# Two blocks of cross-attention, each followed by a routed mixture of experts

A Trainium2 kernel in raw Bass, and a series of changes to it. Each change is traced through the code, then its result is given.

The kernel runs two blocks in one program: each attends from 1024 tokens to 77 context rows per batch, then routes tokens to eight experts and adds the results to the residual. Five engine streams are written by hand, and only counting semaphores order them. Attention goes through 16 units of four heads and 256 tokens; PE writes scores, transposed maxima and products into the eight PSUM banks, while ACT and DVE read them back into SBUF. The lists `PE_QUERIES`, `ACT_QUERIES` and `DVE_QUERIES` fix the turn at which each engine issues each query step. Expert rows travel through the DRAM buffers `sent` and `back`, with the row transfers loaded by SP and returned by indirect DMAs from gpsimd.

## The inputs

The reference program's inputs, by name, type and shape:

~~~text
x: float32 [2, 512, 128]
ctx_1024: float32 [2, 77, 128]
L0_xattn_Wqkv: float32 [384, 128]
L0_xattn_Wout: float32 [128, 128]
L0_xattn_b_out: float32 [128]
L0_xattn_Wgate: float32 [128, 128]
L0_xattn_b_gate: float32 [128]
L0_xattn_gamma: float32 [128]
L0_xattn_beta: float32 [128]
L0_ffn_Wg: float32 [128, 8]
L0_ffn_bg: float32 [8]
L0_ffn_W1: float32 [8, 128, 512]
L0_ffn_b1: float32 [8, 512]
L0_ffn_W2: float32 [8, 512, 128]
L0_ffn_b2: float32 [8, 128]
L1_xattn_W_Q: float32 [128, 128]
L1_xattn_b_Q: float32 [128]
L1_xattn_W_K: float32 [128, 128]
L1_xattn_b_K: float32 [128]
L1_xattn_W_V: float32 [128, 128]
L1_xattn_b_V: float32 [128]
L1_xattn_W_O: float32 [128, 128]
L1_xattn_b_O: float32 [128]
L1_ffn_router_w: float32 [8, 128]
L1_ffn_w1: float32 [8, 128, 512]
L1_ffn_w2: float32 [8, 512, 128]
~~~

## The kernel

This version passes the check below. Parts that the changes do not touch are left out, as marked.

~~~python
import numpy as np
import concourse.bass as bass
from concourse import mybir
from contextlib import ExitStack
B, T, D = 2, 512, 128
KV = 77
H, DH = 16, 8
P = 128
TILES = B * T // P
TB = T // P
KP = KV + 1
Q4 = 4
BN = 128
NEAR = P * BN // T + 2
LOW = 64
ST = 3 * H // Q4 * DH
GT = 2
GROUPS = TILES // GT
GQ = GT * P
UG = H // Q4
UNITS = UG * GROUPS
AHEAD = 2
RING = 4
E, K2 = 8, 2
FF = 512
FC = FF // P
SLOT = 384
SC = SLOT // P
PIECE = 2
PIECES = E // PIECE
RAWS = 3
NSLOT = E * SLOT
NPAIR = B * T * K2
ROW = D + 1
CAP_D = int(1.25 * B * T * K2 / E) + 1
EPS = 1e-5
SCALE = DH ** -0.5
GATE_DIV = float(np.float32(1.0) / np.float32(1.0 + 1e-6))
WARM_START = 13
WARM_SUM = 12
WARM_TAIL = [0, 2]
WARM_ROWS = [3, 3]
C_COS, C_SIN, C_MASK = 0, T, 2 * T
C_IOTA = C_MASK + Q4
C_PAIR = C_IOTA + E
C_BROW = C_PAIR + TILES * K2
C_BCOL = C_BROW + TB * KP
C_END = C_BCOL + TB * P
R_BOUT, R_BGATE, R_BO, R_BV, R_BG, R_B2 = 0, D, 2 * D, 3 * D, 4 * D, 4 * D + E
R_END = R_B2 + E * D
V_GAMMA, V_BETA, V_BOUT, V_BQ, V_BK, V_B1 = 0, 1, 2, 3, 4, 5
V_END = V_B1 + E * FC
W_FIRST = 5
W_NAMES = ["q0", "q0p", "k0", "k0p", "v0", "out0", "gate0", "q1", "k1", "v1", "o1"]
PE_STEPS = [dict(gate3=5, project=4, gate=7, turn=9, logits=10, ranks=11, next_context=8, next_parts=10,
                 next_keys=11, turn3=7, logits3=9, ranks3=10),
            dict(project=4, turn=7, logits=7, ranks=9)]
DVE_STEPS = [dict(attended=5, projected3=6, residual3=7, hidden3=9, projected=8, residual=9, hidden=10,
                  choose=12, slots=13, next_context=11, next_parts=13, next_keys=14, choose3=11, slots3=12),
             dict(attended=5, residual=7, hidden=8, choose=10, slots=11)]
ACT_STEPS = [dict(projected3=4, tanh3=5, projected=5, tanh=7, copies=8, turned=9),
             dict(copies=9, turned=7)]
POOL_STEPS = [dict(deviation=10, residual=12, send=15),
              dict(deviation=5, residual=7, send=10)]
PE_QUERIES = [[(-1, "tokens", 0), (-1, "queries", 0), (-1, "keys", 0), (-1, "tokens", 1), (-1, "tokens", 2),
               (-1, "queries", 1), (-1, "stack", 0), (-1, "queries", 2), (-1, "tokens", 3), (-1, "stack", 1),
               (0, "queries", 3), (1, "stack", 2), (3, "stack", 3)],
              [(-1, "tokens", 0), (-1, "queries", 0), (-1, "tokens", 1), (-1, "tokens", 2), (-1, "queries", 1),
               (-1, "stack", 0), (-1, "tokens", 3), (-1, "queries", 2), (-1, "stack", 1), (0, "queries", 3),
               (1, "stack", 2), (3, "stack", 3)]]
ACT_QUERIES = [[(-1, "tokens", 0), (-1, "keys", 0), (-1, "tokens", 1), (-1, "high", 0), (-1, "tokens", 2),
                (-1, "high", 1), (-1, "stack", 0), (-1, "tokens", 3), (-1, "high", 2), (-1, "stack", 1),
                (0, "high", 3), (1, "stack", 2), (2, "stack", 3)],
               [(-1, "tokens", 0), (-1, "keys", 0), (-1, "high", 0), (-1, "tokens", 1), (-1, "high", 1),
                (-1, "tokens", 2), (-1, "stack", 0), (-1, "tokens", 3), (-1, "high", 2), (-1, "stack", 1),
                (1, "high", 3), (1, "stack", 2), (2, "stack", 3)]]
DVE_QUERIES = [[(-1, "rotated", 0), (-1, "keys", 0), (-1, "rotated", 1), (-1, "stack", 0), (-1, "rotated", 2),
                (-1, "bias", 0), (-1, "stack", 1), (0, "rotated", 3), (1, "stack", 2), (2, "stack", 3),
                (3, "keys", 1)],
               [(-1, "sum", 0), (-1, "sum", 1), (-1, "norm", 0), (-1, "sum", 2), (-1, "norm", 1),
                (-1, "sum", 3), (-1, "norm", 2), (-1, "norm", 3), (-1, "low", 0), (-1, "low", 1),
                (-1, "stack", 0), (-1, "low", 2), (-1, "stack", 1), (1, "low", 3), (1, "stack", 2),
                (2, "stack", 3)]]
WEIGHT_TURNS = [[6, 7, 8, 9], [3, 4, 5, 6]]
def at_turn(queries, turn):
    return [(name, g) for when, name, g in queries if when == turn]
def due(steps, u):
    for name, delay in steps.items():
# ... lines 89 to 98 left out
    def weights(out):
        inv = BN / out
        at = (np.arange(out) + 0.5) * inv - 0.5
        w = np.maximum(0.0, 1.0 - np.abs(at[None, :] - np.arange(BN)[:, None]) / max(inv, 1.0))
        return w / w.sum(axis=0, keepdims=True)
# ... lines 104 to 128 left out
def two_block_kernel(nc, x, ctx, consts, sq, cols, rows, wg, wr, w1b, w2b, w1d, w2d, out):
    F32, BF16, U32 = mybir.dt.float32, mybir.dt.bfloat16, mybir.dt.uint32
    F32R = mybir.dt.float32r
    ALU = mybir.AluOpType
    ACT = mybir.ActivationFunctionType
    AX = mybir.AxisListType
    with ExitStack() as stack:
        def sb(name, shape, dt=F32):
            return stack.enter_context(nc.sbuf_tensor(name, shape, dt))
        def sem(name):
            return stack.enter_context(nc.semaphore(name))
        sent = [nc.dram_tensor(f"sent{m}", (NSLOT, ROW), F32, kind="Internal").ap() for m in range(2)]
        back = [nc.dram_tensor(f"back{m}", (NPAIR, D), F32, kind="Internal").ap() for m in range(2)]
# ... lines 142 to 177 left out
        khi = sb("khi", [P, B, KP], F32R)
        klo = sb("klo", [P, B, KP], F32R)
        krep = sb("krep", [ST, UG, B * KP])
        qst = sb("qst", [P, UG, B * T], F32R)
        kst = sb("kst", [P, B, H, KP], F32R)
        vpad = sb("vpad", [KV, B, H, 32])
        onepad = sb("onepad", [KV, 4, 32])
        peak = sb("peak", [P, 2, GT, Q4], F32R)
        probT = sb("probT", [P, RING, Q4, GQ])
        bkey = sb("bkey", [P, TB, KP], F32R)
        btok = sb("btok", [P, TB, P], F32R)
        spare = sb("spare", [1, 4])
        one = sb("one", [1, P])
        attT = sb("attT", [P, B, T])
# ... lines 192 to 216 left out
        got = xe[:].rearrange("p e c d -> p (e c d)")[:, 0:TILES * K2 * D]\
            .rearrange("p (t k d) -> p t k d", t=TILES, k=K2)
        raw = hT[:].rearrange("p a f s -> p (a f s)").rearrange("p (n e f) -> p n e f", e=PIECE, f=FF)
        most = sb("most", [P, 1])
        mostu = sb("mostu", [P, 1], U32)
        wover = sb("wover", [P, TILES, E])
        overh = hT[:].rearrange("p a f s -> p (a f s)")[:, 0:FC * T].rearrange("p (f t) -> p f t", f=FC)
        ps = stack.enter_context(nc.psum_tensor("ps", [P, 8, 512], F32))
        BS, BK, BND, BMX, BY, BR = 0, 2, 4, 5, 6, 7
        STACK_BANKS = [BS, BK, BY, BY]
        def tokens_bank(g):
            return (BR, BND)[g % 2]
        def queries_bank(g):
            return (BY, BMX, BY, BND)[g]
        def weight(name):
            return sqw[:, W_NAMES.index(name), :]
        s_ctx = sem("ctx_loaded")
        s_x = [sem(f"x_loaded{b}") for b in range(B)]
        s_sq = sem("square_weights_loaded")
        s_cst = sem("constants_loaded")
# ... lines 237 to 319 left out
        CAP = [SLOT, CAP_D]
        EVEN = [c + c % 2 for c in CAP]
        def place(u):
            g, j = divmod(u, UG)
            return g // (GROUPS // B), GQ * g, j
        def stacked(g, i):
            return (qst[0:ST, 2 * i:2 * i + 2, GQ * g:GQ * g + GQ],
                    ps[0:ST, STACK_BANKS[g] + i, :].rearrange("p (j t) -> p j t", j=2))
        def chunk_rows(cap, c):
            return min(P, cap - P * c)
        def overflows(eng):
            eng.wait_ge(s_most, 1)
            return eng.If(eng.value_load(mostu[0:1, 0:1], min_val=0, max_val=B * T) > SLOT)
        block = stack.enter_context(nc.Block())
        @block.sync
        def _(sp):
            xt = x.rearrange("b (t p) d -> p (b t) d", p=P)
            sp.dma_start(ctxs[:], ctx.rearrange("b k d -> k b d")).then_inc(s_ctx, 16)
            for b in range(B):
                sp.dma_start(xres[:, TB * b:TB * b + TB, :], xt[:, TB * b:TB * b + TB, :]).then_inc(s_x[b], 16)
            square = sq.rearrange("p (n d) -> p n d", d=D)
            sp.dma_start(sqw[:, 0:W_FIRST, :], square[:, 0:W_FIRST, :]).then_inc(s_sq, 16)
            sp.dma_start(sqw[:, W_FIRST:, :], square[:, W_FIRST:, :]).then_inc(s_rows, 16)
            sp.dma_start(row[:], rows.broadcast_to([P, R_END])).then_inc(s_rows, 16)
            sp.dma_start(router[:, 0, :], wg).then_inc(s_rows, 16)
            sp.dma_start(router[:, 1, :], wr).then_inc(s_rows, 16)
            def blanks(m):
                for e in range(E):
                    sp.dma_start(sent[m][e * SLOT:(e + 1) * SLOT, :].rearrange("(c p) d -> p c d", p=P),
                                 blank[:]).then_inc(s_blank[m], 16)
                for n in range(TILES):
                    sp.dma_start(back[m][n * GQ:(n + 1) * GQ, :].rearrange("(c p) d -> p c d", p=P),
                                 blank[:, 0:K2, 0:D]).then_inc(s_blank[m], 16)
            def first_weights(m, k):
                if k >= RAWS:
                    sp.wait_ge(s_w1lo[m], k - RAWS + 1)
                w = (w1b, w1d)[m].rearrange("p (n e f) -> p n e f", e=PIECE, f=FF)
                sp.dma_start(raw[:, k % RAWS], w[:, k]).then_inc(s_w1[k], 16)
            sp.wait_ge(s_set, 2)
            blanks(0)
            for k in range(RAWS):
                first_weights(0, k)
            sp.dma_start(w2[:], w2b.rearrange("p (e c d) -> p e c d", e=E, c=FC)).then_inc(s_w2[0], 16)
            blanks(1)
            for k in range(RAWS, PIECES):
                first_weights(0, k)
            for m in range(2):
                sp.wait_ge(s_sent[m], 16 * NPAIR // P)
                for e in range(E):
                    if m == 1:
                        sp.wait_ge(s_pair[0], e + 1)
                        sp.wait_ge(s_xT[0], e + 1)
                    sp.dma_start(xe[:, e, :, :], sent[m][e * SLOT:(e + 1) * SLOT, :]
                                 .rearrange("(c p) d -> p c d", p=P)).then_inc(s_xe[e], 16)
                sp.wait_ge(s_back[m], 16 * E * SC)
                for g in range(GROUPS):
                    if m == 1:
                        sp.wait_ge(s_sum[0], GT * (g + 1))
                    sp.dma_start(got[:, GT * g:GT * g + GT, :, :],
                                 back[m][g * GQ * K2:(g + 1) * GQ * K2, :].rearrange("(t p k) d -> p t k d", p=P, k=K2))\
                      .then_inc(s_got[g], 16)
                if m == 0:
                    sp.wait_ge(s_down[0], E)
                    sp.wait_ge(s_sum[0], 1)
                    for k in range(RAWS):
                        first_weights(1, k)
                    sp.dma_start(w2[:], w2d.rearrange("p (e c d) -> p e c d", e=E, c=FC)).then_inc(s_w2[1], 16)
                    for k in range(RAWS, PIECES):
                        first_weights(1, k)
            ot = out.rearrange("b (t p) d -> p (b t) d", p=P)
            for g in range(GROUPS):
                sp.wait_ge(s_sum[1], GT * (g + 1))
                sp.dma_start(ot[:, GT * g:GT * g + GT, :], xres[:, GT * g:GT * g + GT, :]).then_inc(s_out, 16)
            sp.wait_ge(s_out, 16 * GROUPS)
        @block.gpsimd
        def _(pool):
# ... lines 396 to 399 left out
            pool.memset(ones[:], 1.0).then_inc(s_iset, 1)
            pool.memset(onepad[:], 0.0).then_inc(s_iset, 1)
            pool.memset(vpad[:], 0.0).then_inc(s_iset, 1)
            pool.memset(one[:], 1.0).then_inc(s_iset, 1)
            pool.memset(sel[:].bitcast(F32), 0.0).then_inc(s_iset, 1)
            pool.memset(blank[:, :, 0:D], 0.0).then_inc(s_set, 1)
            pool.memset(blank[:, :, D:ROW], float(NPAIR)).then_inc(s_set, 1)
            pool.wait_ge(s_iset, 8)
            pool.affine_select(out=square, in_=square, compare_op=ALU.not_equal, fill=1.0, base=0,
                               pattern=[[-1, P]], channel_multiplier=1).then_inc(s_iset, 1)
            pool.wait_ge(s_iset, 9)
            pool.tensor_copy(identr[:], square).then_inc(s_set, 1)
            step = [0]
            def link(ins):
                step[0] += 1
                ins.then_inc(s_pool, 1)
                pool.wait_ge(s_pool, step[0])
            count = [0]
            def deviations(var, parts=P):
                count[0] += 1
                pool.wait_ge(s_var, count[0])
                link(pool.tensor_scalar_add(vare[0:parts, var], mv[0:parts, var, 1], EPS))
                pool.tensor_tensor(rstd[0:parts, var], vare[0:parts, var], power[0:parts, var],
                                   ALU.pow).then_inc(s_rstd, 1)
            def of_batch(b):
                return slice(TB * b, TB * b + TB)
            def of_group(g):
                return slice(GT * g, GT * g + GT)
# ... lines 428 to 437 left out
            def residual(g):
                pool.wait_ge(s_hid[1], g + 1)
                pool.tensor_tensor(base[:, of_group(g), :], xres[:, of_group(g), :], hidk[:, of_group(g), 0, 0:D],
                                   ALU.add).then_inc(s_base, 1)
            def low_weights(m, k):
                pool.wait_ge(s_w1hi[m], k + 1)
                w = slice(PIECE * k, PIECE * k + PIECE)
                pool.tensor_tensor(w1lo[:, w, :], raw[:, k % RAWS], w1hi[:, w, :].bitcast(F32), ALU.subtract)\
                    .then_inc(s_w1lo[m], 1)
# ... lines 447 to 458 left out
            def give_back(m):
                for e in range(E):
                    pool.wait_ge(s_xe[e], 16 * (m + 1))
                    if m == 1:
                        pool.wait_ge(s_back[0], 16 * E * SC)
                    pool.tensor_copy(pairu[:, e, :], xe[:, e, :, D]).then_inc(s_pair[m], 1)
                for e in range(E):
                    pool.wait_ge(s_pair[m], e + 1)
                    pool.wait_ge(s_ye[m], e + 1)
                    for c in range(SC):
                        n = chunk_rows(CAP[m], c)
                        pool.indirect_dma_start(
                            back[m], bass.IndirectOffsetOnAxis(ap=pairu[0:n, e, c:c + 1], axis=0),
                            ye[0:n, e, c, :], None, bounds_check=NPAIR - 1, oob_is_err=False).then_inc(s_back[m], 16)
            def rotary_sum(g):
                pool.wait_ge(s_rope, g + 1)
                q = q32[:, g % 2, :]
                pool.tensor_tensor(q, q, ropeb[:, g % 2, :], ALU.add).then_inc(s_qsum, 1)
            def low_queries(g):
                pool.wait_ge(s_qhi, g + 1)
                if g >= 2:
                    pool.wait_ge(s_qrep, g - 1)
                pool.tensor_tensor(qlo[:, g % 2, :], q32[:, g % 2, :], qhi[:, g % 2, :].bitcast(F32), ALU.subtract)\
                    .then_inc(s_qlo, 1)
            deviations(slice(0, B), KV)
            for b in range(B):
                deviations(of_batch(b))
            pool.affine_select(out=tri[:], in_=tri[:], compare_op=ALU.is_gt, fill=0.0, base=0,
                               pattern=[[1, P]], channel_multiplier=-1).then_inc(s_set, 1)
            for j in range(4):
                pool.memset(onepad[:, j, DH * j:DH * j + DH], 1.0).then_inc(s_set, 1)
            pool.wait_ge(s_set, 3)
            blocks = ident.rearrange("p (j c) -> p j c", j=UG)
            n = ST // 3
            pool.tensor_copy(sel[:, 0, :, 0:n], blocks).then_inc(s_set, 1)
            pool.tensor_copy(sel[:, 1, :, n:2 * n], blocks).then_inc(s_set, 1)
            pool.tensor_copy(sel[:, 0, :, 2 * n:3 * n], blocks).then_inc(s_set, 1)
            for b in range(B):
                deviations(of_batch(b))
# ... lines 498 to 519 left out
        def _(act):
# ... lines 521 to 528 left out
            def high_weights(m, k):
                act.wait_ge(s_w1[k], 16 * (m + 1))
                act.copy(w1hi[:, PIECE * k:PIECE * k + PIECE, :], raw[:, k % RAWS]).then_inc(s_w1hi[m], 1)
            def load_table(func, n):
                act.activation(spare[0:1, n:n + 1], one[0:1, 0:1], func)
            def maxima(a, u):
                b, at, j = place(u)
                act.wait_ge(s_pkT[a], u + 1)
                act.copy(qst[ST:ST + Q4, j, at:at + GQ], ps[0:Q4, BMX, GQ * (u % 2):GQ * (u % 2) + GQ])\
                   .then_inc(s_pkTsb[a], 1)
            def attention(a, u):
                if u == 0:
                    maxima(a, 0)
                g, rest = divmod(u - AHEAD - 1, UG)
                if rest == UG - 1 and 0 <= g < GROUPS:
                    act.wait_ge(s_pv[a], UG * (g + 1))
                    if g >= 1:
                        act.wait_ge(s_att[a], g)
                    act.copy(numden, ps[:, BND, :].rearrange("p (i t) -> p i t", i=2)).then_inc(s_nd[a], 1)
                if u < UNITS:
                    act.wait_ge(s_st[a], u + 1)
                    if u >= RING:
                        act.wait_ge(s_pv[a], u - RING + 1)
                    act.activation(probT[0:KV, u % RING].rearrange("p (i q) t -> p i (q t)", i=2),
                                   ps[0:KV, BK:BK + 2, :], ACT.Exp).then_inc(s_exp[a], 1)
                if u + 1 < UNITS:
                    maxima(a, u + 1)
            def tanh(a, g):
                act.wait_ge(s_z, g + 1)
                act.activation(norm[:, GT * g:GT * g + GT, :], ps[:, BY, 0:GQ].rearrange("p (t d) -> p t d", t=GT),
                               ACT.Tanh, scale=0.5).then_inc(s_tanh, 1)
            def projected(a, g):
                act.wait_ge(s_yz, g + 1)
                act.activation(yT, ps[:, BY, 0:GQ], ACT.Identity, bias=col[:, V_BOUT:V_BOUT + 1]).then_inc(s_yT, 1)
            def copies(m, g):
                act.wait_ge(s_hid[m], g + 1)
                s = slice(GT * g, GT * g + GT)
                act.copy(hidk[:, s, 1, 0:D], hidk[:, s, 0, 0:D]).then_inc(s_hidk[m], 1)
            def turned(m, g):
                act.wait_ge(s_hTp[m], g + 1)
                b, at = divmod(g, GROUPS // B)
                act.copy(inT[:, b, GQ * at:GQ * at + GQ], ps[:, BR, 0:GQ]).then_inc(s_hTsb[m], 1)
            def weights(m):
                act.wait_ge(s_dif[m], GROUPS)
                act.activation(wexp[:], wdif[:], ACT.Exp).then_inc(s_wexp[m], 1)
            steps = dict(projected=projected, tanh=tanh, copies=copies, turned=turned)
            def experts(m):
                act.wait_ge(s_w1lo[m], PIECES)
                for e in range(E):
                    for f in range(FC):
                        n = FC * e + f
                        act.wait_ge(s_up[m], n + 1)
                        if e >= 2:
                            act.wait_ge(s_down[m], e - 1)
                        bias = col[:, V_B1 + n:V_B1 + n + 1] if m == 0 else 0.0
                        act.activation(hT[:, e % 2, f, 0:CAP[m]], ps[:, 2 + n % 4, 0:CAP[m]], ACT.Silu,
                                       bias=bias).then_inc(s_silu[m], 1)
            def keys_out(a):
                act.wait_ge(s_krep, a + 1)
                rep = ps[0:ST, BND:BND + 2, :].rearrange("p i (j c) -> p (i j) c", j=2)
                act.copy(krep[:], rep[:, :, 0:B * KP]).then_inc(s_krepsb, 1)
            def attention_input(a, g):
                act.wait_ge(s_inTp, GROUPS * a + g + 1)
                b, at = divmod(g, GROUPS // B)
                dst = inT[:, b, GQ * at:GQ * at + GQ]
                if a == 0:
                    act.activation(dst, ps[:, tokens_bank(g), 0:GQ], ACT.Identity, scale=col[:, V_GAMMA:V_GAMMA + 1],
                                   bias=col[:, V_BETA:V_BETA + 1]).then_inc(s_inT, 1)
                else:
                    act.copy(dst, ps[:, tokens_bank(g), 0:GQ]).then_inc(s_inT, 1)
            def high_queries(a, g):
                if g >= 2:
                    act.wait_ge(s_qrep, GROUPS * a + g - 1)
                if a == 0:
                    act.wait_ge(s_qsum, g + 1)
                    act.copy(qhi[:, g % 2, :], q32[:, g % 2, :]).then_inc(s_qhi, 1)
                else:
                    act.wait_ge(s_q, GROUPS + g + 1)
                    act.activation(qhi[:, g % 2, :], ps[:, queries_bank(g), 0:GQ], ACT.Identity,
                                   bias=col[:, V_BQ:V_BQ + 1]).then_inc(s_qhi, 1)
            def stack_half(a, g):
                act.wait_ge(s_qrep, GROUPS * a + g + 1)
                act.copy(*stacked(g, 0)).then_inc(s_qstA, 1)
            def query_steps(a, turn):
                for name, g in at_turn(ACT_QUERIES[a], turn):
                    if name == "tokens":
                        attention_input(a, g)
                    elif name == "high":
                        high_queries(a, g)
                    elif name == "stack":
                        stack_half(a, g)
                    elif a == 0:
                        keys_out(0)
            for a in range(2):
                if a == 1:
                    load_table(ACT.Exp, 3)
                query_steps(a, -1)
                if a == 0:
                    load_table(ACT.Exp, 2)
                for u in range(UNITS + max(ACT_STEPS[a].values())):
                    query_steps(a, u)
                    attention(a, u)
                    if u in WEIGHT_TURNS[a]:
                        high_weights(a, WEIGHT_TURNS[a].index(u))
                    for name, g in due(ACT_STEPS[a], u):
# ... lines 634 to 652 left out
        def _(dve):
            order = {s_dve: 0, s_oorder: 0}
            def link(ins, on=s_dve):
                order[on] += 1
                ins.then_inc(on, 1)
                dve.wait_ge(on, order[on])
            def variances(src, n, at, parts=P):
                for k in range(n):
                    last = dve.bn_stats(stats[0:parts, at + k, :], src[:, k, :])
# ... lines 662 to 665 left out
            group = [0]
            def normed(dst, src, n, at, parts=P):
                group[0] += 1
                dve.wait_ge(s_rstd, group[0])
# ... lines 670 to 673 left out
            def attention(a, u):
                if u < UNITS:
                    dve.wait_ge(s_sc[a], u + 1)
                    s = ps[:, BS:BS + 2, 0:Q4 * KP].rearrange("p i (q k) -> p i q k", q=Q4)[:, :, :, 0:KV]
                    dve.tensor_reduce(peak[:, u % 2], s, AX.X, ALU.max, negate=True).then_inc(s_peak[a], 1)
            def rows_of(g):
                return slice(GT * g, GT * g + GT)
            def attended(a, g):
                dve.wait_ge(s_nd[a], g + 1)
                b, at = divmod(g, GROUPS // B)
                link(dve.reciprocal(rden, numden[:, 1]))
                dve.tensor_tensor(attT[:, b, GQ * at:GQ * at + GQ], numden[:, 0], rden, ALU.mult)\
                   .then_inc(s_att[a], 1)
# ... lines 687 to 710 left out
            def hidden(m, g):
                if m == 1 and g == 0:
                    dve.wait_ge(s_sent[0], 16 * NPAIR // P)
                normed(hidk[:, rows_of(g), 0, 0:D], xres[:, rows_of(g), :], GT, GT * g).then_inc(s_hid[m], 1)
# ... lines 715 to 785 left out
            def next_context(m, g):
                if g == GROUPS - 1:
                    dve.wait_ge(s_ctxT, 2)
                    dve.tensor_copy(kinT[:], ps[:, BS, 0:B * KV].rearrange("p (b k) -> p b k", b=B)).then_inc(s_kin, 1)
            def next_parts(m, g):
                if g == GROUPS - 1:
                    keys_and_values(1)
            def next_keys(m, g):
                if g == GROUPS - 1:
                    for b in range(B):
                        stack_keys(1, b)
# ... lines 797 to 814 left out
            def stack_half(a, g):
                dve.wait_ge(s_qrep, GROUPS * a + g + 1)
                dve.tensor_copy(*stacked(g, 1)).then_inc(s_qstD, 1)
            def experts(m):
                def rows(e):
                    dve.wait_ge(s_xT[m], e + 1)
                    if e >= 2:
                        dve.wait_ge(s_up[m], FC * (e - 1))
                    x = ps[:, e % 2, 0:EVEN[m]]
                    dve.tensor_copy(xhi[:, e % 2, 0:EVEN[m]], x).then_inc(s_xhi[m], 1)
                    dve.wait_ge(s_xhi[m], e + 1)
                    dve.tensor_tensor(xlo[:, e % 2, 0:EVEN[m]], x, xhi[:, e % 2, 0:EVEN[m]].bitcast(F32), ALU.subtract)\
                       .then_inc(s_xTsb[m], 1)
                def outputs(e):
                    dve.wait_ge(s_down[m], e + 1)
                    if m == 1 and e == 0:
                        dve.wait_ge(s_back[0], 16 * E * SC)
                    for c in range(SC):
                        n = chunk_rows(CAP[m], c)
                        src = ps[0:n, 6 + e % 2, c * P:(c + 1) * P]
                        if m == 0:
                            last = dve.tensor_tensor(ye[0:n, e, c, :], src, row[0:n, R_B2 + e * D:R_B2 + (e + 1) * D],
                                                     ALU.add)
                        else:
                            last = dve.tensor_copy(ye[0:n, e, c, :], src)
                    last.then_inc(s_ye[m], 1)
                def weights():
                    dve.wait_ge(s_wexp[m], 1)
                    link(dve.tensor_scalar(wden[:], wexp[:], 1.0, None, ALU.add))
                    link(dve.reciprocal(wtok[:, :, 0], wden[:]))
                    link(dve.tensor_tensor(wtok[:, :, 1], wexp[:], wtok[:, :, 0], ALU.mult))
                weights()
                rows(0)
                for e in range(E + 1):
                    if e + 1 < E:
                        rows(e + 1)
                    if e >= 1:
                        outputs(e - 1)
# ... lines 853 to 865 left out
            def before_attention(g):
                combine(0, g)
                dve.wait_ge(s_sum[0], GT * (g + 1))
                variances(xres[:, rows_of(g), :], GT, GT * g)
            def attention_norm(g):
                normed(norm[:, rows_of(g), :], xres[:, rows_of(g), :], GT, GT * g).then_inc(s_norm, 1)
# ... lines 872 to 900 left out
            def query_steps(a, turn):
                for name, g in at_turn(DVE_QUERIES[a], turn):
                    if name == "sum":
                        before_attention(g)
                    elif name == "norm":
                        attention_norm(g)
                    elif name == "rotated":
                        queries(g)
                    elif name == "low":
                        low_queries(g)
                    elif name == "stack":
                        stack_half(a, g)
                    elif name == "keys":
                        stack_keys(0, g)
                    else:
                        bias_parts()
# ... lines 917 to 952 left out
            for g in range(GROUPS):
                combine(1, g)
        @block.tensor
        def _(pe):
            def warm_up(n, bank=BR):
                for _ in range(n):
                    pe.matmul(ps[:, bank, 0:GQ], ident, blank[:, 0:2, 0:D], start=True, stop=True)
            def transposed(bank, src, n, parts=P):
                for k in range(n):
                    last = pe.matmul(ps[:, bank, k * parts:(k + 1) * parts], src(k), ident[0:parts, 0:parts],
                                     start=True, stop=True, is_transpose=True)
                return last
            def scores(a, u):
                b, at, j = place(u)
                if j == 0:
                    pe.wait_ge(s_qstA, GROUPS * a + u // UG + 1)
                    pe.wait_ge(s_qstD, GROUPS * a + u // UG + 1)
                if u % (UNITS // B) == 0:
                    pe.wait_ge(s_kvsb, B * a + b + 1)
                if u >= 1:
                    pe.wait_ge(s_peak[a], u)
                for i in range(GT):
                    last = pe.matmul(ps[:, BS + i, 0:Q4 * KP], qst[0:ST, j, at + i * P:at + (i + 1) * P],
                                     kst[0:ST, b, Q4 * j:Q4 * j + Q4, :].rearrange("p q k -> p (q k)"),
                                     start=True, stop=True)
                last.then_inc(s_sc[a], 1)
            def maxima(a, u):
                pe.wait_ge(s_peak[a], u + 1)
                for i in range(GT):
                    at = GQ * (u % 2) + i * P
                    last = pe.matmul(ps[0:Q4, BMX, at:at + P], peak[:, u % 2, i, :], identr[:], start=True, stop=True)
                last.then_inc(s_pkT[a], 1)
            def shifted_scores(a, u):
                b, at, j = place(u)
                pe.wait_ge(s_pkTsb[a], u + 1)
                if u == 0:
                    pe.wait_ge(s_qstA, GROUPS * a + 2)
                    pe.wait_ge(s_qstD, GROUPS * a + 2)
                    if a == 0:
                        pe.wait_ge(s_bfac, 2)
                if u >= 1:
                    pe.wait_ge(s_exp[a], u)
                for q in range(Q4):
                    last = pe.matmul(ps[0:KP, BK + q // 2, GQ * (q % 2):GQ * (q % 2) + GQ],
                                     kst[0:ST + Q4, b, Q4 * j + q, :], qst[0:ST + Q4, j, at:at + GQ],
                                     start=True, stop=(a == 1))
                    for i in range(GT if a == 0 else 0):
                        t = (at // P + i) % TB
                        o = GQ * (q % 2) + i * P
                        last = pe.matmul(ps[0:KP, BK + q // 2, o:o + P], bkey[0:LOW + NEAR, t, :],
                                         btok[0:LOW + NEAR, t, :], start=False, stop=(i == GT - 1))
                last.then_inc(s_st[a], 1)
            def attend(a, u):
                b, at, j = place(u)
                pe.wait_ge(s_exp[a], u + 1)
                if u == 0:
                    pe.wait_ge(s_qstA, GROUPS * (a + 1))
                    pe.wait_ge(s_qstD, GROUPS * (a + 1))
                    pe.wait_ge(s_kvfree, a + 1)
                if j == 0 and u >= UG:
                    pe.wait_ge(s_nd[a], u // UG)
                for den in range(2):
                    for q in range(Q4):
                        w = onepad[:, j, :] if den else vpad[:, b, Q4 * q + j, :]
                        last = pe.matmul(ps[32 * q:32 * q + 32, BND, den * GQ:den * GQ + GQ], w,
                                         probT[0:KV, u % RING, q, :], start=(j == 0 and not den), stop=(j == UG - 1),
                                         skip_group_check=True)
                last.then_inc(s_pv[a], 1)
            def project(a, g):
                pe.wait_ge(s_att[a], g + 1)
                if g >= 1:
                    pe.wait_ge(s_tanh if a == 0 else s_yread, g if a == 0 else GROUPS + g)
                b, at = divmod(g, GROUPS // B)
                q0 = GQ * at
                if a == 0:
                    pe.matmul(ps[:, BY, 0:GQ], weight("out0"), attT[:, b, q0:q0 + GQ], start=True, stop=True)
                for k in range(GT):
                    o = (GQ if a == 0 else 0) + k * D
                    last = pe.matmul(ps[:, BY, o:o + D], attT[:, b, q0 + k * P:q0 + (k + 1) * P],
                                     weight("out0" if a == 0 else "o1"), start=True, stop=True)
                last.then_inc(s_yz, 1)
# ... lines 1034 to 1041 left out
            def turn(m, g):
                pe.wait_ge(s_hid[m], g + 1)
                if g >= 1:
                    pe.wait_ge(s_slot[m], g)
                if m == 1 and g == 0:
                    pe.wait_ge(s_inT, 2 * GROUPS)
                transposed(BR, lambda k: hidk[:, GT * g + k, 0, 0:D], GT).then_inc(s_hTp[m], 1)
            def logits(m, g):
                pe.wait_ge(s_hTsb[m], g + 1)
# ... lines 1051 to 1077 left out
                last.then_inc(s_kv, 1)
            def stack_k(a):
                pe.wait_ge(s_ksplit, a + 1)
                n = ST // 3
                for j in range(UG):
                    for i, part in enumerate((khi, khi, klo)):
                        last = pe.matmul(ps[n * i:n * i + n, BND + j // 2, 256 * (j % 2):256 * (j % 2) + B * KP],
                                         ident[:, n * j:n * j + n], part[:].bitcast(F32).rearrange("p b k -> p (b k)"),
                                         start=True, stop=True)
                last.then_inc(s_krep, 1)
            def next_context(m, g):
                if g == GROUPS - 1:
                    pe.wait_ge(s_peak[0], UNITS)
                    transposed(BS, lambda k: ctxs[:, k, :], B, KV).then_inc(s_ctxT, 1)
            def next_parts(m, g):
                if g == GROUPS - 1:
                    pe.wait_ge(s_exp[0], UNITS)
                    project_kv(1)
            def next_keys(m, g):
                if g == GROUPS - 1:
                    pe.wait_ge(s_nd[0], GROUPS)
                    stack_k(1)
            steps = dict(project=project, gate=gate, turn=turn, logits=logits, ranks=ranks, next_context=next_context,
                         next_parts=next_parts, next_keys=next_keys)
            def stack_q(a, g):
                pe.wait_ge(s_qlo, GROUPS * a + g + 1)
                if a == 0 and g == 1:
                    pe.wait_ge(s_kvfree, 1)
                if g == 3:
                    pe.wait_ge(s_qstA, GROUPS * a + 3)
                    pe.wait_ge(s_qstD, GROUPS * a + 3)
                for j in range(UG):
                    for i, part in enumerate((qhi, qlo)):
                        last = pe.matmul(ps[0:ST, STACK_BANKS[g] + j // 2, GQ * (j % 2):GQ * (j % 2) + GQ], sel[:, i, j, :],
                                         part[:, g % 2, :], start=(i == 0), stop=(i == 1))
                last.then_inc(s_qrep, 1)
            def tokens_in(a, g):
                pe.wait_ge(s_norm, g // (GROUPS // B) + 1 if a == 0 else B + g + 1)
                if g >= 2:
                    pe.wait_ge(s_inT, GROUPS * a + g - 1)
# ... lines 1118 to 1120 left out
            def project_q(a, g):
# ... lines 1122 to 1124 left out
                if g >= 2:
                    pe.wait_ge(s_rope if a == 0 else s_qlo, g - 1 if a == 0 else GROUPS + g - 1)
                last = pe.matmul(ps[:, queries_bank(g), 0:GQ], weight(f"q{a}"), q, start=True, stop=True)
                if a == 0:
                    last = pe.matmul(ps[:, queries_bank(g), GQ:2 * GQ], weight("q0p"), q, start=True, stop=True)
                last.then_inc(s_q, 1)
            def query_steps(a, turn):
                for name, g in at_turn(PE_QUERIES[a], turn):
                    if name == "tokens":
                        tokens_in(a, g)
                    elif name == "queries":
                        project_q(a, g)
                    elif name == "keys":
                        stack_k(0)
                    else:
                        stack_q(a, g)
            def attention(a):
                query_steps(a, -1)
                scores(a, 0)
                query_steps(a, 0)
                maxima(a, 0)
                scores(a, 1)
                query_steps(a, 1)
                for u in range(UNITS + max(PE_STEPS[a].values())):
                    if u < UNITS:
                        shifted_scores(a, u)
                    query_steps(a, u + 2)
                    if u + 1 < UNITS:
                        maxima(a, u + 1)
                    if u + 2 < UNITS:
                        scores(a, u + 2)
                    if AHEAD <= u < UNITS + AHEAD:
                        attend(a, u - AHEAD)
                    if u >= UNITS + AHEAD:
                        warm_up(WARM_TAIL[a], 1)
                    for name, g in due(PE_STEPS[a], u):
                        steps[name](a, g)
            def experts(m):
                cap = CAP[m]
                pe.wait_ge(s_w2[m], 16)
                pe.wait_ge(s_w1lo[m], PIECES)
                pe.wait_ge(s_slot[m], GROUPS)
                if m == 0:
                    pe.wait_ge(s_most, 1)
                    pe.wait_ge(s_kvfree, 2)
                def rows_in(e):
                    pe.wait_ge(s_xe[e], 16 * (m + 1))
                    if e >= 2:
                        pe.wait_ge(s_xTsb[m], e - 1)
                    for c in range(SC):
                        n = chunk_rows(EVEN[m], c)
                        last = pe.matmul(ps[:, e % 2, c * P:c * P + n], xe[0:n, e, c, 0:D], ident[0:n, 0:n],
                                         start=True, stop=True, is_transpose=True)
                    last.then_inc(s_xT[m], 1)
                def up(e):
                    pe.wait_ge(s_xTsb[m], e + 1)
                    for f in range(FC):
                        n = FC * e + f
                        if n >= 4:
                            pe.wait_ge(s_silu[m], n - 3)
                        parts = ((w1hi, xhi), (w1hi, xlo), (w1lo, xhi))
                        for i, (w, x) in enumerate(parts):
                            last = pe.matmul(ps[:, 2 + n % 4, 0:EVEN[m]], w[:, e, f * P:(f + 1) * P],
                                             x[:, e % 2, 0:EVEN[m]], start=(i == 0), stop=(i == len(parts) - 1))
                        last.then_inc(s_up[m], 1)
                def down(e):
                    pe.wait_ge(s_silu[m], FC * (e + 1))
                    if e >= 2:
                        pe.wait_ge(s_ye[m], e - 1)
                    for c in range(SC):
                        n = chunk_rows(cap, c)
                        for f in range(FC):
                            last = pe.matmul(ps[0:n, 6 + e % 2, c * P:(c + 1) * P], hT[:, e % 2, f, c * P:c * P + n],
                                             w2[:, e, f, :], start=(f == 0), stop=(f == FC - 1))
                    last.then_inc(s_down[m], 1)
                pe.wait_ge(s_sent[m], 16 * NPAIR // P)
                warm_up(WARM_ROWS[m], 2)
                rows_in(0)
                for e in range(E + 1):
                    if e + 1 < E:
                        rows_in(e + 1)
                    if e < E:
                        up(e)
                    if e >= 1:
                        down(e - 1)
# ... lines 1210 to 1215 left out
            pe.wait_ge(s_set, 11)
            pe.wait_ge(s_kones, B)
            pe.wait_ge(s_iset, 8)
            pe.wait_ge(s_rows, 64)
            attention(0)
            experts(0)
            pe.wait_ge(s_ye[0], E)
            with overflows(pe):
                for e in range(E):
                    for b in range(B):
                        n = B * e + b
                        for f in range(FC):
                            if n >= 1:
# ... lines 1229 to 1245 left out
def partner(w):
    return w.reshape(D, H, 2, DH // 2)[:, :, ::-1, :].reshape(D, D)
def grouped(w):
    return w.reshape(-1, Q4, H // Q4, DH).transpose(0, 2, 1, 3).reshape(-1, D)
def kernel(x, ctx_1024, L0_xattn_Wqkv, L0_xattn_Wout, L0_xattn_b_out, L0_xattn_Wgate, L0_xattn_b_gate,
# ... lines 1251 to 1265 left out
    def up(w):
        return w.transpose(1, 0, 2).reshape(P, E * FF)
    def down(w):
        return w.reshape(E, FC, P, D).transpose(2, 0, 1, 3).reshape(P, E * FC * D)
# ... lines 1270 to 1278 left out
    args = [nc.dram_tensor(k, v.shape, mybir.dt.from_np(v.dtype), kind="ExternalInput").ap() for k, v in arrays.items()]
    out = nc.dram_tensor("out", (B, T, D), mybir.dt.float32, kind="ExternalOutput").ap()
# ... lines 1281 to 1284 left out
~~~

## The check

Each version is built for the chip and then run in the instruction-level simulator with its race detector on. The run must end, and the outputs must be finite and agree with the reference within bounds. A version can fail by a data race (a PSUM bank conflict among them), a semaphore race, a deadlock, NaN or inf, wrong values, a read of memory that it has not written, or a refusal by the build. The simulator fills memory that was never written with NaN and refuses most reads of bytes that still belong to an earlier tile.

## Change 1, to the kernel above

This one passes the check and is taken as given; a later change starts from it.

~~~diff
--- before.py
+++ after.py
@@ -620,11 +620,8 @@
                     elif a == 0:
                         keys_out(0)
             for a in range(2):
-                if a == 1:
-                    load_table(ACT.Exp, 3)
                 query_steps(a, -1)
-                if a == 0:
-                    load_table(ACT.Exp, 2)
+                load_table(ACT.Exp, 2 + a)
                 for u in range(UNITS + max(ACT_STEPS[a].values())):
                     query_steps(a, u)
                     attention(a, u)
@@ -956,7 +953,7 @@
         def _(pe):
             def warm_up(n, bank=BR):
                 for _ in range(n):
-                    pe.matmul(ps[:, bank, 0:GQ], ident, blank[:, 0:2, 0:D], start=True, stop=True)
+                    pe.matmul(ps[:, bank, 0:GQ], ident[:], blank[:, 0:2, 0:D], start=True, stop=True)
             def transposed(bank, src, n, parts=P):
                 for k in range(n):
                     last = pe.matmul(ps[:, bank, k * parts:(k + 1) * parts], src(k), ident[0:parts, 0:parts],
~~~

## Change 2, on top of change 1

~~~diff
--- before.py
+++ after.py
@@ -73,13 +73,13 @@
                 (0, "high", 3), (1, "stack", 2), (2, "stack", 3)],
                [(-1, "tokens", 0), (-1, "keys", 0), (-1, "high", 0), (-1, "tokens", 1), (-1, "high", 1),
                 (-1, "tokens", 2), (-1, "stack", 0), (-1, "tokens", 3), (-1, "high", 2), (-1, "stack", 1),
-                (1, "high", 3), (1, "stack", 2), (2, "stack", 3)]]
+                (0, "high", 3), (1, "stack", 2), (2, "stack", 3)]]
 DVE_QUERIES = [[(-1, "rotated", 0), (-1, "keys", 0), (-1, "rotated", 1), (-1, "stack", 0), (-1, "rotated", 2),
                 (-1, "bias", 0), (-1, "stack", 1), (0, "rotated", 3), (1, "stack", 2), (2, "stack", 3),
                 (3, "keys", 1)],
                [(-1, "sum", 0), (-1, "sum", 1), (-1, "norm", 0), (-1, "sum", 2), (-1, "norm", 1),
                 (-1, "sum", 3), (-1, "norm", 2), (-1, "norm", 3), (-1, "low", 0), (-1, "low", 1),
-                (-1, "stack", 0), (-1, "low", 2), (-1, "stack", 1), (1, "low", 3), (1, "stack", 2),
+                (-1, "stack", 0), (-1, "low", 2), (-1, "stack", 1), (0, "low", 3), (1, "stack", 2),
                 (2, "stack", 3)]]
 WEIGHT_TURNS = [[6, 7, 8, 9], [3, 4, 5, 6]]
 def at_turn(queries, turn):
@@ -953,7 +953,7 @@
         def _(pe):
             def warm_up(n, bank=BR):
                 for _ in range(n):
-                    pe.matmul(ps[:, bank, 0:GQ], ident[:], blank[:, 0:2, 0:D], start=True, stop=True)
+                    pe.matmul(ps[:, bank, 0:GQ], ident, blank[:, 0:2, 0:D], start=True, stop=True)
             def transposed(bank, src, n, parts=P):
                 for k in range(n):
                     last = pe.matmul(ps[:, bank, k * parts:(k + 1) * parts], src(k), ident[0:parts, 0:parts],
~~~

The change moves the second attention's group 3 "high" and "low" steps from turn 1 to turn 0, and passes `ident` without a slice in `warm_up`. Two things are to be checked: whether the turn 0 waits on `s_q`, `s_qhi` and `s_qlo` form no cycle with `s_sc` and `s_peak`, and whether group 1 has been read from `qhi` and `qlo` before group 3 overwrites it.

`GROUPS` is 4, so ACT's `high_queries(1, 3)` waits for `s_qrep` 6 and `s_q` 8. PE supplies 6 with `stack_q(1, 1)` in turn -1, and 8 with `(0, "queries", 3)`, issued after `scores(1, 0)` and ahead of `maxima(1, 0)`. That `project_q` waits for `s_qlo` 6, from the turn -1 step `low` 1. ACT calls `query_steps(a, u)` ahead of `attention(a, u)`, so `s_qhi` reaches 8 before ACT waits on `s_pkT[1]`. DVE's `low` 3 can therefore proceed, and its first reduce needs only `s_sc[1]` 1 from `scores(1, 0)`. Whichever DVE takes first, neither needs `s_peak[1]`, so no cycle forms.

Groups 1 and 3 share half `g % 2` = 1. `stack_q(1, 1)` waits for `s_qlo` 6, reads both `qhi` and `qlo`, then makes `s_qrep` 6. ACT waits for 6 before overwriting `qhi`. DVE's `("stack", 1)` in turn -1 waits in `stack_half` for `GROUPS * a + g + 1` = 6, ahead of its write of `qlo`. Group 1 has been read in both buffers.

Verdict: it passes the check.

Result: the version passed the check.

## Change 3, on top of change 2

~~~diff
--- before.py
+++ after.py
@@ -182,7 +182,7 @@
         kst = sb("kst", [P, B, H, KP], F32R)
         vpad = sb("vpad", [KV, B, H, 32])
         onepad = sb("onepad", [KV, 4, 32])
-        peak = sb("peak", [P, 2, GT, Q4], F32R)
+        peak = sb("peak", [P, 2, GT, Q4])
         probT = sb("probT", [P, RING, Q4, GQ])
         bkey = sb("bkey", [P, TB, KP], F32R)
         btok = sb("btok", [P, TB, P], F32R)
@@ -222,12 +222,12 @@
         wover = sb("wover", [P, TILES, E])
         overh = hT[:].rearrange("p a f s -> p (a f s)")[:, 0:FC * T].rearrange("p (f t) -> p f t", f=FC)
         ps = stack.enter_context(nc.psum_tensor("ps", [P, 8, 512], F32))
-        BS, BK, BND, BMX, BY, BR = 0, 2, 4, 5, 6, 7
-        STACK_BANKS = [BS, BK, BY, BY]
+        BS, BK, BNUM, BDEN, BY, BR = 0, 2, 4, 5, 6, 7
+        STACK_BANKS = [BS, BK, BY, BNUM]
         def tokens_bank(g):
-            return (BR, BND)[g % 2]
+            return (BR, BNUM)[g % 2]
         def queries_bank(g):
-            return (BY, BMX, BY, BND)[g]
+            return (BY, BDEN)[g % 2]
         def weight(name):
             return sqw[:, W_NAMES.index(name), :]
         s_ctx = sem("ctx_loaded")
@@ -534,8 +534,7 @@
             def maxima(a, u):
                 b, at, j = place(u)
                 act.wait_ge(s_pkT[a], u + 1)
-                act.copy(qst[ST:ST + Q4, j, at:at + GQ], ps[0:Q4, BMX, GQ * (u % 2):GQ * (u % 2) + GQ])\
-                   .then_inc(s_pkTsb[a], 1)
+                act.copy(qst[ST:ST + Q4, j, at:at + GQ], ps[ST:ST + Q4, BK + u % 2, 0:GQ]).then_inc(s_pkTsb[a], 1)
             def attention(a, u):
                 if u == 0:
                     maxima(a, 0)
@@ -544,7 +543,7 @@
                     act.wait_ge(s_pv[a], UG * (g + 1))
                     if g >= 1:
                         act.wait_ge(s_att[a], g)
-                    act.copy(numden, ps[:, BND, :].rearrange("p (i t) -> p i t", i=2)).then_inc(s_nd[a], 1)
+                    act.copy(numden, ps[:, BNUM:BDEN + 1, 0:GQ]).then_inc(s_nd[a], 1)
                 if u < UNITS:
                     act.wait_ge(s_st[a], u + 1)
                     if u >= RING:
@@ -585,7 +584,7 @@
                                        bias=bias).then_inc(s_silu[m], 1)
             def keys_out(a):
                 act.wait_ge(s_krep, a + 1)
-                rep = ps[0:ST, BND:BND + 2, :].rearrange("p i (j c) -> p (i j) c", j=2)
+                rep = ps[0:ST, BNUM:BNUM + 2, :].rearrange("p i (j c) -> p (i j) c", j=2)
                 act.copy(krep[:], rep[:, :, 0:B * KP]).then_inc(s_krepsb, 1)
             def attention_input(a, g):
                 act.wait_ge(s_inTp, GROUPS * a + g + 1)
@@ -953,7 +952,7 @@
         def _(pe):
             def warm_up(n, bank=BR):
                 for _ in range(n):
-                    pe.matmul(ps[:, bank, 0:GQ], ident, blank[:, 0:2, 0:D], start=True, stop=True)
+                    pe.matmul(ps[:, bank, 0:GQ], ident[:], blank[:, 0:2, 0:D], start=True, stop=True)
             def transposed(bank, src, n, parts=P):
                 for k in range(n):
                     last = pe.matmul(ps[:, bank, k * parts:(k + 1) * parts], src(k), ident[0:parts, 0:parts],
@@ -976,8 +975,8 @@
             def maxima(a, u):
                 pe.wait_ge(s_peak[a], u + 1)
                 for i in range(GT):
-                    at = GQ * (u % 2) + i * P
-                    last = pe.matmul(ps[0:Q4, BMX, at:at + P], peak[:, u % 2, i, :], identr[:], start=True, stop=True)
+                    last = pe.matmul(ps[ST:ST + Q4, BK + u % 2, i * P:(i + 1) * P], peak[:, u % 2, i, :], ident[:],
+                                     start=True, stop=True)
                 last.then_inc(s_pkT[a], 1)
             def shifted_scores(a, u):
                 b, at, j = place(u)
@@ -1008,12 +1007,11 @@
                     pe.wait_ge(s_kvfree, a + 1)
                 if j == 0 and u >= UG:
                     pe.wait_ge(s_nd[a], u // UG)
-                for den in range(2):
+                for bank in (BNUM, BDEN):
                     for q in range(Q4):
-                        w = onepad[:, j, :] if den else vpad[:, b, Q4 * q + j, :]
-                        last = pe.matmul(ps[32 * q:32 * q + 32, BND, den * GQ:den * GQ + GQ], w,
-                                         probT[0:KV, u % RING, q, :], start=(j == 0 and not den), stop=(j == UG - 1),
-                                         skip_group_check=True)
+                        w = vpad[:, b, Q4 * q + j, :] if bank == BNUM else onepad[:, j, :]
+                        last = pe.matmul(ps[32 * q:32 * q + 32, bank, 0:GQ], w, probT[0:KV, u % RING, q, :],
+                                         start=(j == 0), stop=(j == UG - 1))
                 last.then_inc(s_pv[a], 1)
             def project(a, g):
                 pe.wait_ge(s_att[a], g + 1)
@@ -1078,7 +1076,7 @@
                 n = ST // 3
                 for j in range(UG):
                     for i, part in enumerate((khi, khi, klo)):
-                        last = pe.matmul(ps[n * i:n * i + n, BND + j // 2, 256 * (j % 2):256 * (j % 2) + B * KP],
+                        last = pe.matmul(ps[n * i:n * i + n, BNUM + j // 2, 256 * (j % 2):256 * (j % 2) + B * KP],
                                          ident[:, n * j:n * j + n], part[:].bitcast(F32).rearrange("p b k -> p (b k)"),
                                          start=True, stop=True)
                 last.then_inc(s_krep, 1)
@@ -1100,9 +1098,6 @@
                 pe.wait_ge(s_qlo, GROUPS * a + g + 1)
                 if a == 0 and g == 1:
                     pe.wait_ge(s_kvfree, 1)
-                if g == 3:
-                    pe.wait_ge(s_qstA, GROUPS * a + 3)
-                    pe.wait_ge(s_qstD, GROUPS * a + 3)
                 for j in range(UG):
                     for i, part in enumerate((qhi, qlo)):
                         last = pe.matmul(ps[0:ST, STACK_BANKS[g] + j // 2, GQ * (j % 2):GQ * (j % 2) + GQ], sel[:, i, j, :],
~~~

The change splits numerators and denominators into banks `BNUM` and `BDEN`, moves the transposed maxima to partitions from `ST` in the `BK` banks, and makes `peak` plain F32. Two things are to be checked: whether `maxima` and `shifted_scores` share those banks without disturbing each other's unread data, and whether `stack_q(a, 3)` finds `BNUM` and `BDEN` free without its former `s_qstA` and `s_qstD` waits.

`ST` is 96, so `maxima` writes partitions 96 to 99, the fourth quadrant of `BK + u % 2`. `shifted_scores` writes 0 to 77 and Exp reads 0 to 76, all in the first three. The Trainium skill's PSUM page makes the zero region bank by written quadrants and lets engines use different quadrants of a bank together, so neither side clears or collides with the other. Reuse is ordered: `maxima(a, u + 1)` follows `shifted_scores(a, u)`, which waits for `s_pkTsb[a]` u + 1, so earlier maxima are already copied. `peak` and `ident[:]` are now both F32 operands.

`stack_q(a, 3)` writes banks 4 and 5. Bank 5 held query group 3, whose reads precede the `s_qlo` count it waits for. Bank 4 held token group 3; ACT's copy of it precedes `high` 3 in ACT's FIFO, hence that same `s_qlo`. The removed waits guarded `BY`, which group 2 no longer shares. It is issued at u = 1; `attend(a, 0)` comes at u = 2 and waits for `GROUPS * (a + 1)` on `s_qstA` and `s_qstD`, so both halves are read before numerators arrive.

Verdict: it passes the check.

Result: the version passed the check.

## Change 4, on top of change 2

~~~diff
--- before.py
+++ after.py
@@ -379,7 +379,7 @@
                                  back[m][g * GQ * K2:(g + 1) * GQ * K2, :].rearrange("(t p k) d -> p t k d", p=P, k=K2))\
                       .then_inc(s_got[g], 16)
                 if m == 0:
-                    sp.wait_ge(s_down[0], E)
+                    sp.wait_ge(s_down[0], SC * E)
                     sp.wait_ge(s_sum[0], 1)
                     for k in range(RAWS):
                         first_weights(1, k)
@@ -464,9 +464,9 @@
                     pool.tensor_copy(pairu[:, e, :], xe[:, e, :, D]).then_inc(s_pair[m], 1)
                 for e in range(E):
                     pool.wait_ge(s_pair[m], e + 1)
-                    pool.wait_ge(s_ye[m], e + 1)
                     for c in range(SC):
                         n = chunk_rows(CAP[m], c)
+                        pool.wait_ge(s_ye[m], SC * e + c + 1)
                         pool.indirect_dma_start(
                             back[m], bass.IndirectOffsetOnAxis(ap=pairu[0:n, e, c:c + 1], axis=0),
                             ye[0:n, e, c, :], None, bounds_check=NPAIR - 1, oob_is_err=False).then_inc(s_back[m], 16)
@@ -579,7 +579,7 @@
                         n = FC * e + f
                         act.wait_ge(s_up[m], n + 1)
                         if e >= 2:
-                            act.wait_ge(s_down[m], e - 1)
+                            act.wait_ge(s_down[m], SC * (e - 1))
                         bias = col[:, V_B1 + n:V_B1 + n + 1] if m == 0 else 0.0
                         act.activation(hT[:, e % 2, f, 0:CAP[m]], ps[:, 2 + n % 4, 0:CAP[m]], ACT.Silu,
                                        bias=bias).then_inc(s_silu[m], 1)
@@ -823,18 +823,18 @@
                     dve.tensor_tensor(xlo[:, e % 2, 0:EVEN[m]], x, xhi[:, e % 2, 0:EVEN[m]].bitcast(F32), ALU.subtract)\
                        .then_inc(s_xTsb[m], 1)
                 def outputs(e):
-                    dve.wait_ge(s_down[m], e + 1)
                     if m == 1 and e == 0:
                         dve.wait_ge(s_back[0], 16 * E * SC)
                     for c in range(SC):
                         n = chunk_rows(CAP[m], c)
                         src = ps[0:n, 6 + e % 2, c * P:(c + 1) * P]
+                        dve.wait_ge(s_down[m], SC * e + c + 1)
                         if m == 0:
-                            last = dve.tensor_tensor(ye[0:n, e, c, :], src, row[0:n, R_B2 + e * D:R_B2 + (e + 1) * D],
+                            done = dve.tensor_tensor(ye[0:n, e, c, :], src, row[0:n, R_B2 + e * D:R_B2 + (e + 1) * D],
                                                      ALU.add)
                         else:
-                            last = dve.tensor_copy(ye[0:n, e, c, :], src)
-                    last.then_inc(s_ye[m], 1)
+                            done = dve.tensor_copy(ye[0:n, e, c, :], src)
+                        done.then_inc(s_ye[m], 1)
                 def weights():
                     dve.wait_ge(s_wexp[m], 1)
                     link(dve.tensor_scalar(wden[:], wexp[:], 1.0, None, ALU.add))
@@ -1186,14 +1186,14 @@
                         last.then_inc(s_up[m], 1)
                 def down(e):
                     pe.wait_ge(s_silu[m], FC * (e + 1))
-                    if e >= 2:
-                        pe.wait_ge(s_ye[m], e - 1)
                     for c in range(SC):
-                        n = chunk_rows(cap, c)
+                        n, k = chunk_rows(cap, c), SC * e + c
+                        if k >= 2:
+                            pe.wait_ge(s_ye[m], k - 1)
                         for f in range(FC):
-                            last = pe.matmul(ps[0:n, 6 + e % 2, c * P:(c + 1) * P], hT[:, e % 2, f, c * P:c * P + n],
+                            last = pe.matmul(ps[0:n, 6 + k % 2, c * P:(c + 1) * P], hT[:, e % 2, f, c * P:c * P + n],
                                              w2[:, e, f, :], start=(f == 0), stop=(f == FC - 1))
-                    last.then_inc(s_down[m], 1)
+                        last.then_inc(s_down[m], 1)
                 pe.wait_ge(s_sent[m], 16 * NPAIR // P)
                 warm_up(WARM_ROWS[m], 2)
                 rows_in(0)
@@ -1216,7 +1216,7 @@
             pe.wait_ge(s_rows, 64)
             attention(0)
             experts(0)
-            pe.wait_ge(s_ye[0], E)
+            pe.wait_ge(s_ye[0], SC * E)
             with overflows(pe):
                 for e in range(E):
                     for b in range(B):
~~~

The change counts `s_down` and `s_ye` per chunk and makes `down` alternate its output bank by the chunk number `k` instead of by expert. Two things are to be checked: whether `outputs` reads each chunk from the bank to which `down` wrote it, and whether the `s_ye` wait at `k - 1` keeps `down` out of a bank until its earlier chunk has been read.

`down` now writes chunk `k = SC * e + c` to bank `6 + k % 2`. For expert 0 that is chunk 0 in bank 6, chunk 1 in bank 7, chunk 2 in bank 6. `outputs` still takes `src = ps[0:n, 6 + e % 2, c * P:(c + 1) * P]`, bank 6 for all three. Chunk 1 is thus read from a bank to which `down` did not write it.

The wait `pe.wait_ge(s_ye[m], k - 1)` lets chunk 2 start once `s_ye[0]` is 1, when chunk 0 has been read. That is enough only if chunk 1 is read from bank 7. DVE finishes chunk 0, raises `s_ye[0]` to 1, and goes on to chunk 1 as soon as `s_down[0]` is 2. PE is released by that `s_ye[0]` of 1 and writes chunk 2 into bank 6 while DVE reads columns 128 to 255 of bank 6.

No semaphore separates those two, and the columns being disjoint does not matter within one bank and quadrant. The wrong data of chunk 1 is a second fault, but it shows only when outputs are compared; the bank race is met at the read itself.

Verdict: it fails with a data race.

Result: the version failed with a data race.

~~~text
PsumBankConflict: PSUM bank conflict (core 0): DVE READ(ps) and the earlier PE WRITE(ps) both use PSUM bank 6, partitions 0-31, and nothing orders them: the earlier instruction is PE instruction #616 and engine DVE is only synchronized with PE instructions through #612. Two engines may not access one 2048-byte PSUM bank within the same 32-partition quadrant at the same time, reads included and whether or not their bytes overlap (here partitions 0-127 on PE and 0-127 on DVE): the bank is one single-ported RAM per partition and the hardware does not arbitrate. On trn2 the NEFF runs to completion and NRT reports TRAINIUM_NC_ERROR_TYPE_PSUM_COLLISION (NRT_EXEC_COMPLETED_WITH_ERR, code 1004), a colliding read can return corrupted data and a colliding Activation or DVE write is mostly dropped; measured for every pairing of a PE write, an Activation read or write and a DVE read or write in one block, clean across quadrants and across banks. Order the two with a semaphore wait, or put them on different banks. (neuron-cc's scheduler fences such pairs, in a pass concourse does not run; Tile serializes the accesses to each PSUM bank.)
[cut]
~~~
